# A change to a kernel

A Trainium2 kernel in raw Bass. Each change is traced through the code before it is run; then its result is given, and at the end why.

## The inputs

From the reference program:

~~~python
kernel_name = 'mk_prb_d4_jaxref_r8_2ae51d'
~~~

The reference program's inputs, by name, type and shape:

~~~text
L0_attn_x: float32 [16, 256, 128]
L0_attn_log_A: float32 [128, 64]
L0_attn_B_param: float32 [128, 64]
L0_attn_C_param: float32 [128, 64]
L0_attn_D_param: float32 [128]
L0_attn_log_dt: float32 [128]
L0_attn_ln_gamma: float32 [128]
L0_attn_ln_beta: float32 [128]
L0_attn_W_out: float32 [128, 128]
L0_attn_b_out: float32 [128]
L0_ffn_ln_scale: float32 [128]
L0_ffn_ln_bias: float32 [128]
L0_ffn_gate_w: float32 [8, 128]
L0_ffn_Wg: float32 [8, 128, 256]
L0_ffn_Wu: float32 [8, 128, 256]
L0_ffn_Wd: float32 [8, 256, 128]
L0_ffn_sWg: float32 [128, 256]
L0_ffn_sWu: float32 [128, 256]
L0_ffn_sWd: float32 [256, 128]
L1_attn_Wq: float32 [128, 128]
L1_attn_Wk: float32 [128, 128]
L1_attn_Wv: float32 [128, 128]
L1_attn_Wo: float32 [128, 128]
L1_attn_bo: float32 [128]
L1_ffn_w_gate: int32 [384, 128]
L1_ffn_w_up: int32 [384, 128]
L1_ffn_w_down: int32 [128, 384]
L2_attn_Wq: float32 [128, 128]
L2_attn_bq: float32 [128]
L2_attn_Wk: float32 [128, 128]
L2_attn_bk: float32 [128]
L2_attn_Wv: float32 [128, 128]
L2_attn_bv: float32 [128]
L2_attn_Wo: float32 [128, 128]
L2_attn_bo: float32 [128]
L2_ffn_w1_w: float32 [512, 128]
L2_ffn_w1_s: float32 [512]
L2_ffn_w2_w: float32 [512, 128]
L2_ffn_w2_s: float32 [512]
L2_ffn_h1_w: float32 [512, 512]
L2_ffn_h1_s: float32 [512]
L2_ffn_h2_w: float32 [512, 512]
L2_ffn_h2_s: float32 [512]
L2_ffn_w3_w: float32 [128, 512]
L2_ffn_w3_s: float32 [128]
L3_attn_Wq: float32 [128, 128]
L3_attn_Wk: float32 [128, 128]
L3_attn_Wv: float32 [128, 128]
L3_attn_Wo: float32 [128, 128]
L3_ffn_cn_w1: float32 [128, 128]
L3_ffn_cn_b1: float32 [128]
L3_ffn_cn_w2: float32 [128, 64]
L3_ffn_cn_b2: float32 [64]
L3_ffn_cn_w3: float32 [64, 32]
L3_ffn_cn_b3: float32 [32]
L3_ffn_cn_w4: float32 [32, 1]
L3_ffn_cn_b4: float32 [1]
L3_ffn_gc_w1: float32 [128, 64]
L3_ffn_gc_b1: float32 [64]
L3_ffn_gc_w2: float32 [64, 32]
L3_ffn_gc_b2: float32 [32]
L3_ffn_gc_w3: float32 [32, 1]
L3_ffn_gc_b3: float32 [1]
L3_ffn_adaptive_range: float32 [1]
~~~

## The kernel

This version passes the check below. Parts that the changes do not touch are left out, as marked.

~~~python
from collections import namedtuple
from contextlib import ExitStack
import concourse.bass as bass
from concourse import mybir
F32 = mybir.dt.float32
F16 = mybir.dt.float16
I32 = mybir.dt.int32
ALU = mybir.AluOpType
ACT = mybir.ActivationFunctionType
AX = mybir.AxisListType
P = 128
BATCH, SEQ, DM = 16, 256, 128
TILES = BATCH * SEQ // P
CHUNK = 512
NCH = BATCH * SEQ // CHUNK
TPC = CHUNK // P
NST = 64
NE = 8
# ... lines 19 to 76 left out
def layer0(k, ctx):
# ... lines 78 to 95 left out
    before, ones16 = sb("tokens_ahead", [P, P], F16), sb("ones16", [P, P], F16)
# ... lines 97 to 109 left out
    pr, first, second, tmp = (sb(f"gate_{n}", [P, TILES, NE]) for n in ("p", "first", "second", "tmp"))
# ... lines 111 to 122 left out
    kernel_rows, sums, y_bias = (a[:].rearrange("p t e -> p (t e)") for a in (pr, tmp, second))
# ... lines 124 to 185 left out
    def chunk(c):
        return sl(c * CHUNK, CHUNK)
    with nc.Block() as block:
        @block.sync
        def _(sp):
# ... lines 191 to 260 left out
            with sp.Fori(0, STEPS // TW - 1) as i:
# ... lines 262 to 305 left out
        def _(pool):
# ... lines 307 to 330 left out
            pool.memset(before[:], 1.0).then_inc(const, 1)
# ... lines 332 to 340 left out
            pool.affine_select(out=before[:], in_=before[:], compare_op=ALU.is_ge, fill=0.0, base=-1,
# ... lines 342 to 381 left out
        def _(act):
# ... lines 383 to 434 left out
            def copy_y(step):
                a, m = step
                act.wait_ge(c_mm, a * 2 + m + 1)
                if not isinstance(a, int) or a >= 1:
# ... lines 439 to 453 left out
            with act.Fori(0, NCH // 2 - 2) as i:
# ... lines 455 to 457 left out
            with act.Fori(0, (STEPS - NCH) // 2) as i:
                for m in range(2):
                    copy_y((i + NCH // 2, m))
            def rows_high(quad):
                a, r = quad
                act.wait_ge(q_turned, a * 4 + r + 1)
                if not isinstance(a, int) or a * 4 + r:
# ... lines 465 to 489 left out
        def _(pe):
# ... lines 491 to 544 left out
            def ranks():
# ... lines 546 to 548 left out
                pe.matmul(ahead, before[:], chosen[:], start=True, stop=True, skip_group_check=True)
                pe.matmul(totals, ones16[:], chosen[:], start=True, stop=True, skip_group_check=True).then_inc(rank_mm, 1)
            def product(bank, n, it, c):
                at = chunk(c)
# ... lines 553 to 618 left out
            with pe.Fori(0, NCH // TW) as i:
# ... lines 620 to 624 left out
            with pe.Fori(0, (STEPS - NCH) // TW) as i:
                for w in range(TW):
                    convolve((i + NCH // TW, w))
            def turn_rows(quad):
                a, r = quad
                pe.wait_ge(xg_in[r], a * 16 + 16)
                if not isinstance(a, int) or a * 4 + r:
# ... lines 632 to 680 left out
            with pe.Fori(0, 4) as j:
# ... lines 682 to 717 left out
        def _(dve):
# ... lines 719 to 799 left out
            def pick_second():
                link(dve.scalar_tensor_tensor(out=tmp[:], in0=first[:], scalar=-2.0, in1=pr[:], op0=ALU.mult, op1=ALU.add))
                pick(second, tmp, top[:, 1, :])
                dve.tensor_tensor(chosen[:].rearrange("p (t e) -> p t e", e=NE), first[:], second[:],
# ... lines 804 to 816 left out
            def slots():
# ... lines 818 to 839 left out
                for n, own in enumerate((first, second)):
# ... lines 841 to 871 left out
            def take(step):
                a, m = step
                if not isinstance(a, int) or a:
# ... lines 875 to 956 left out
            with dve.Fori(0, NCH // 2 - 1) as i:
# ... lines 958 to 963 left out
            with dve.Fori(0, (STEPS - NCH) // 2 - 1) as i:
# ... lines 965 to 974 left out
                quad_gated(of_four(q), of_four(q + 1) if q + 1 < QUADS else None)
                if q % 2 == 0 and q // 2 <= NCH:
                    residual(of_two(q // 2 - 1))
                    add_out(of_two(q // 2 - 1))
            for c in range(NCH):
                final_statistics(c)
ROWS = 4
HB = 3
class Heads:
    def __init__(self, k, tag, ctx):
        self.tag = tag
        self.qs, self.ks = k.stacked[tag]
        self.s_in = [k.sem(f"{tag}_sin{m}") for m in range(2)]
        self.v_set, self.blk_set = k.sem(f"{tag}_vs"), k.sem(f"{tag}_bs")
        self.stored = [k.sem(f"{tag}_st{m}") for m in range(HB)]
        self.hi = k.sb(f"{tag}_hi_sb", [P, HB, 2, CHUNK], F16, ctx=ctx)
        self.lo = k.sb(f"{tag}_lo_sb", [P, HB, 2, CHUNK], F16, ctx=ctx)
        self.qst = [k.sb(f"{tag}_qst{m}", [P, NG, SEQ], F16, ctx=ctx) for m in range(2)]
        self.kst = [k.sb(f"{tag}_kst{m}", [P, NG, SEQ], F16, ctx=ctx) for m in range(2)]
        self.qbl = [k.sb(f"{tag}_qbl{m}", [P, NG, 4, SEQ], F16, ctx=ctx) for m in range(2)]
        self.ksc = [k.sb(f"{tag}_ksc{m}", [P, NG, SEQ], F16, ctx=ctx) for m in range(2)]
        self.va = [k.sb(f"{tag}_va{m}", [P, 2, HEADS, 32], ctx=ctx) for m in range(2)]
    def of_batch(self, stack, b):
        return stack[:, :, sl(b, 1), :].rearrange("(g c) r b t -> (c r) g (b t)", g=NG)
    def pair_columns(self, m, u, first, end):
        heads = self.va[m][:].rearrange("p t (a u j) r -> p (t a) u j r", u=2, j=4)
        return heads[:, :, u, :, 16 * u + first:16 * u + end]
    def load_scores(self, sp, b, m):
        sp.dma_start(self.qst[m][:], self.of_batch(self.qs, b)).then_inc(self.s_in[m], 16)
        sp.dma_start(self.ksc[m][:], self.of_batch(self.ks, b)).then_inc(self.s_in[m], 16)
FeedForward = namedtuple("FeedForward", "pool pe act dve sp added parts_made")
Programs = namedtuple("Programs", "pool pe act dve sp")
Attend = namedtuple("Attend", "pool pe act dve sp p_ready cx_ready x_added")
Front = namedtuple("Front", "cleared pool pe act dve sp z_ready xT_ready lo_done v_done")
def front(k, at, z_out, wq, wk, wv, aggregated):
    nc, tag = k.nc, at.tag
    cleared, retired = k.sem(f"{tag}_cleared"), k.retired
    aggr_done, std_done, rstd_done = k.sem(f"{tag}_aggr"), k.sem(f"{tag}_std"), k.sem(f"{tag}_rstd")
    z_ready, turned, xT_ready = k.sem(f"{tag}_z"), k.sem(f"{tag}_turned"), k.sem(f"{tag}_xT")
    qk_mm, v_mm = k.sem(f"{tag}_qk"), k.sem(f"{tag}_v")
    hi_done, lo_done, v_done = k.sem(f"{tag}_hi"), k.sem(f"{tag}_lo"), k.sem(f"{tag}_vd")
    T_B, Q_B, K_B, V_B = (0, 1), (2, 3), (4, 5), (6, 7)
    mv, std, rstd = k.mv, k.std, k.rstd
    hi, lo, stored = at.hi, at.lo, at.stored
    def z_of(t):
        return k.z8[:, t % 8, :] if z_out is None else z_out[:, t, :]
    def pool_program(pool):
        for s in retired:
            pool.sem_clear(s)
        pool.sem_inc(cleared, 1)
    def pe_program(pe):
        def project(c):
            xc = k.xT[:, c * CHUNK:(c + 1) * CHUNK]
            pe.wait_ge(xT_ready, c + 1)
            for n, (bank, w) in enumerate(((Q_B[c % 2], wq), (K_B[c % 2], wk))):
                if c >= 2:
                    pe.wait_ge(lo_done, (c - 2) * 2 + n + 1)
                pe.matmul(k.ps[:, bank, :], w[:], xc, start=True, stop=True).then_inc(qk_mm, 1)
            if c >= 2:
                pe.wait_ge(v_done, c - 1)
            for t in range(TPC):
                ins = pe.matmul(k.ps[:, V_B[c % 2], t * P:t * P + P], k.xT[:, c * CHUNK + t * P:c * CHUNK + t * P + P],
                                wv[:], start=True, stop=True)
            ins.then_inc(v_mm, 1)
# ... lines 1039 to 1047 left out
    def act_program(act):
# ... lines 1049 to 1066 left out
    def dve_program(dve):
        if not aggregated:
            for n in range(TILES):
                dve.bn_aggr(mv[:, n, :], k.st[:, n, :]).then_inc(aggr_done, 1)
        dve.wait_ge(std_done, 1)
        dve.reciprocal(rstd[:], std[:]).then_inc(rstd_done, 1)
        dve.wait_ge(rstd_done, 1)
        def normalize(c):
            for t in range(c * TPC, c * TPC + TPC):
                if z_out is None and t >= 8:
                    dve.wait_ge(turned, t - 7)
                dve.tensor_scalar(z_of(t), k.x[:, t, :], mv[:, t, 0:1], rstd[:, t:t + 1],
                                  ALU.subtract, ALU.mult).then_inc(z_ready, 1)
        def low_parts(c):
            for n, bank in enumerate((Q_B[c % 2], K_B[c % 2])):
                dve.wait_ge(hi_done, c * 2 + n + 1)
                if c >= HB:
                    dve.wait_ge(stored[c % HB], c // HB * 64)
                dve.tensor_tensor(lo[:, c % HB, n, :], k.ps[:, bank, :], hi[:, c % HB, n, :],
                                  ALU.subtract).then_inc(lo_done, 1)
        for c in range(NCH):
            normalize(c)
            if c >= 2:
                low_parts(c - 2)
            if c == 4:
                for m in range(2):
                    dve.memset(at.va[m][:], 0.0).then_inc(at.v_set, 1)
            if c == 6:
                dve.wait_ge(at.v_set, 2)
                for m in range(2):
                    for u in range(2):
                        dve.memset(at.pair_columns(m, u, HD, HD + 1), 1.0).then_inc(at.v_set, 1)
        low_parts(NCH - 2)
        low_parts(NCH - 1)
# ... lines 1101 to 1119 left out
    return Front(cleared, pool_program, pe_program, act_program, dve_program, sp_program, z_ready, xT_ready, lo_done, v_done)
def attend(k, at, first, wo, bo, st, later=None, prepare=None, filling=None, ahead=None):
# ... lines 1122 to 1147 left out
    def opening(batch):
        return isinstance(batch[0], int) and batch[0] == 0
    def closing(batch):
        return batch is not None and isinstance(batch[0], int) and batch[0] == BATCH // 2 - 1
# ... lines 1152 to 1156 left out
    def steps(engine, step):
# ... lines 1158 to 1161 left out
        with engine.Fori(0, BATCH // 2 - 2) as j:
# ... lines 1163 to 1166 left out
    def sp_program(sp):
# ... lines 1168 to 1185 left out
        def step(new, mid, old, done):
            if new is not None and not isinstance(new[0], int):
                load_scores(new)
            if mid is not None:
                b = b_of(mid)
                load_k(mid)
                if isinstance(b, int) and b < 2:
# ... lines 1193 to 1200 left out
    def pool_program(pool):
# ... lines 1202 to 1230 left out
    def pe_program(pe):
# ... lines 1232 to 1241 left out
        def scores(batch, g):
# ... lines 1243 to 1246 left out
            if opening(batch) or (batch[0] == 1 if isinstance(batch[0], int) else False) and batch[1] == 0 and g == 0:
# ... lines 1248 to 1266 left out
        def scores_T(batch, g, block):
# ... lines 1268 to 1272 left out
            elif m == 0 and n < 6:
# ... lines 1274 to 1300 left out
        def turn_values(batch, max_copied):
# ... lines 1302 to 1306 left out
            for qt in range(2):
                for pair in range(2):
                    at = (qt * 2 + pair) * P
                    ins = pe.transpose(k.ps[:, CT_B, at:at + P], cx[:, batch[1], pair, qt * P:qt * P + P], k.ident[:])
# ... lines 1311 to 1324 left out
        def step(new, mid, old, done):
            ahead = closing(old)
            for g in range(NG):
# ... lines 1328 to 1341 left out
                if mid is not None and g == 0 and not opening(mid):
                    turn_max(mid, mid == (1, 0) if isinstance(mid[0], int) else False)
# ... lines 1344 to 1346 left out
                if done is not None:
                    if g == 1:
                        turn_values(done, mid is not None)
                    elif g == 2:
                        turn_back(done)
                    elif g == 3:
# ... lines 1353 to 1365 left out
    def act_program(act):
# ... lines 1367 to 1369 left out
        def step(new, mid, old, done):
            def turned_back(g):
                if g == 0 and mid is not None:
                    b = b_of(mid)
                    act.wait_ge(mt_mm, b + 2)
                    if not (isinstance(b, int) and b == 0):
# ... lines 1376 to 1401 left out
    def dve_program(dve):
# ... lines 1403 to 1405 left out
        def maxima(batch, g):
            b = b_of(batch)
            if g == 0 and not (isinstance(b, int) and b < 2):
# ... lines 1409 to 1413 left out
        def copy_values(batch, pair):
            b = b_of(batch)
            dve.wait_ge(pv_mm, NG + 1 + b * NG + pair * 2 + 2)
            if pair == 0:
                dve.wait_ge(ct_mm, b + 1)
            dve.tensor_copy(cx[:, batch[1], pair, :], k.ps[:, PV_B, 0:SEQ]).then_inc(cx_ready, 1)
# ... lines 1420 to 1428 left out
        def add_output(batch):
            b = b_of(batch)
            dve.wait_ge(o_mm, b + 2)
            if bo is not None and isinstance(b, int) and b == 0:
# ... lines 1433 to 1436 left out
        def step(new, mid, old, done):
            if ahead is not None and new is None and mid is not None:
                ahead.low_part(dve)
            for g in range(NG):
                if new is not None:
                    maxima(new, g)
                if done is not None:
                    if g == 0:
                        copy_values(done, 1)
                    elif g == 1:
                        normalize(done)
                    elif g == 3:
# ... lines 1449 to 1451 left out
                if g == 3 and new is not None:
                    b = b_of(new)
                    dve.wait_ge(s_free, 1 + b * NG + NG)
                    second = mx[:, new[1], 1, :]
                    dve.tensor_tensor(second, second, mx[:, new[1], 2, :], ALU.min).then_inc(neg_ready, 1)
        steps(dve, step)
    return Attend(pool_program, pe_program, act_program, dve_program, sp_program, p_ready, cx_ready, x_added)
# ... lines 1459 to 1499 left out
def ffn1(k, own, attention, later, norm, st):
# ... lines 1501 to 1503 left out
    down_mm, added, stats_done = k.sem("f1_down"), k.sem("f1_add"), k.sem("f1_stats")
# ... lines 1505 to 1509 left out
    def passes(engine, gated, down, after):
        gated((0, 0), (0, 1))
        last = NCH // 2 - 1
        with engine.Fori(0, last - 1) as j:
# ... lines 1514 to 1530 left out
    def pool_program(pool):
# ... lines 1532 to 1542 left out
    def pe_program(pe):
        def gated(c, following):
            i = c[0] * 2 + c[1]
            if isinstance(i, int) and i == 0:
# ... lines 1547 to 1549 left out
                pe.wait_ge(h_ready, i * KT1 + t + 1)
                own.products(pe, t, c[1])
        def down(c):
            i = c[0] * 2 + c[1]
            pe.wait_ge(h_ready, KT1 + i * KT1 + KT1)
            pe.wait_ge(added, i + 1)
            pe.wait_ge(attention.x_added, 1 + BATCH)
            for t in range(TPC):
                for kt in range(KT1):
                    ins = pe.matmul(k.ps[:, 6 + c[1], t * P:t * P + P], h[:, c[1], kt, t * P:t * P + P], wd[:, kt, :],
                                    start=(kt == 0), stop=(kt == KT1 - 1))
            ins.then_inc(down_mm, 1)
        def after(place):
            if place == 2:
                pe.wait_ge(sg_ready, (NCH - 1) * KT1 + 1)
                norm.turn(pe, 0, 0, 0)
        passes(pe, gated, down, after)
    def act_program(act):
        def high_part(c):
            act.activation(xh[:, c[1], :], k.xT[:, sl((c[0] * 2 + c[1]) * CHUNK, CHUNK)], ACT.Copy).then_inc(xh_done, 1)
        def gated(c, following):
            i = c[0] * 2 + c[1]
            for t in range(KT1):
                act.wait_ge(gate_mm, i * KT1 + t + 1)
                act.wait_ge(h_ready, i * KT1 + t + 1)
                act.activation(sg[:, t, :], k.ps[:, t, :], ACT.Silu).then_inc(sg_ready, 1)
                if t == 0 and following is not None:
                    high_part(following)
        def after(place):
            if place == 0:
                norm.deviation(act, 0)
            elif place == 2:
                norm.high_part(act, 0, 0)
            elif place == 3:
                norm.deviation(act, 1)
        passes(act, gated, lambda c: None, after)
    def dve_program(dve):
        dve.sem_inc(h_ready, KT1)
        dve.sem_inc(added, 2)
        def low_part(c):
            i = c[0] * 2 + c[1]
            dve.wait_ge(xh_done, i + 1)
            dve.tensor_tensor(xl[:, c[1], :], k.xT[:, sl(i * CHUNK, CHUNK)], xh[:, c[1], :],
                              ALU.subtract).then_inc(xl_done, 1)
        def gated(c, following):
            i = c[0] * 2 + c[1]
            dve.wait_ge(added, i + 1)
            for t in range(KT1):
                dve.wait_ge(sg_ready, i * KT1 + t + 1)
                dve.wait_ge(up_mm, i * KT1 + t + 1)
                dve.tensor_tensor(h[:, c[1], t, :], sg[:, t, :], k.ps[:, KT1 + t, :], ALU.mult).then_inc(h_ready, 1)
                if t == 0 and following is not None:
                    low_part(following)
        def down(c):
            i = c[0] * 2 + c[1]
            dve.wait_ge(down_mm, i + 1)
            xs = k.x[:, sl(i * TPC, TPC), :]
            dve.tensor_tensor(xs, xs, k.ps[:, 6 + c[1], :].rearrange("p (t c) -> p t c", c=P),
                              ALU.add).then_inc(added, 1)
            dve.wait_ge(added, i + 3)
            for t in range(TPC):
                dve.bn_stats(k.st[:, sl(i * TPC + t, 1), :], k.x[:, sl(i * TPC + t, 1), :]).then_inc(stats_done, 1)
            if isinstance(i, int):
                aggregate(i * TPC, TPC)
        def aggregate(first, tiles):
            dve.wait_ge(stats_done, first + tiles)
            for t in range(first, first + tiles):
                dve.bn_aggr(k.mv[:, t, :], k.st[:, t, :]).then_inc(norm.aggregated, 1)
        def after(place):
            if place == 0:
                aggregate(0, TILES // 2)
            elif place == 1:
                norm.reciprocals(dve, 0)
                norm.normalize(dve, 0, 0)
            elif place == 2:
                norm.low_part(dve, 0, 0)
            elif place == 3:
                norm.reciprocals(dve, 1)
        passes(dve, gated, down, after)
    return FeedForward(pool_program, pe_program, act_program, dve_program, sp_program, added, parts_made)
HID2 = 512
KT2 = HID2 // P
WIN = 3
class Norm:
    def __init__(self, k):
        self.k = k
        self.aggregated, self.std_done, self.rstd_done = k.sem("n2_aggr"), k.sem("n2_std"), k.sem("n2_rstd")
        self.z_ready, self.turned, self.hi_done, self.lo_done = (k.sem(f"n2_{n}") for n in ("z", "turned", "hi", "lo"))
    def place(self, ctx):
        self.xh, self.xl = (self.k.sb(f"f2_x_{n}", [P, BATCH * SEQ], F16, ctx=ctx) for n in ("hi", "lo"))
    def tiles(self, half):
        return slice(half * TILES // 2, (half + 1) * TILES // 2)
    def deviation(self, act, half):
        at = self.tiles(half)
        act.wait_ge(self.aggregated, (half + 1) * TILES // 2)
        act.activation(self.k.std[:, at], self.k.mv[:, at, 1], ACT.Sqrt, bias=self.k.eps[:, 0:1]).then_inc(self.std_done, 1)
    def reciprocals(self, dve, half):
        at = self.tiles(half)
        dve.wait_ge(self.std_done, half + 1)
        dve.reciprocal(self.k.rstd[:, at], self.k.std[:, at]).then_inc(self.rstd_done, 1)
        dve.wait_ge(self.rstd_done, half + 1)
    def normalize(self, dve, c, m):
        k = self.k
        dve.wait_ge(self.turned, TPC * c + TPC)
        for t in range(TPC):
            at = sl(c * TPC + t, 1)
            dve.tensor_scalar(k.z8[:, m * TPC + t, :], k.x[:, at, :].rearrange("p a d -> p (a d)"),
                              k.mv[:, at, 0:1].rearrange("p a d -> p (a d)"), k.rstd[:, at],
                              ALU.subtract, ALU.mult).then_inc(self.z_ready, 1)
    def turn(self, pe, c, bank, m):
# ... lines 1660 to 1671 left out
def layer2(k, norm, before, kk, v, st):
    nc, w, xh, xl = k.nc, k.w, norm.xh, norm.xl
# ... lines 1674 to 1702 left out
    def pool_program(pool):
        pool.memset(kk[:, :, 0:WIN - 1], 0.0).then_inc(prep, 1)
# ... lines 1705 to 1707 left out
        for c in range(NCH):
            pool.wait_ge(norm.z_ready, c * TPC + TPC)
            xc = k.x[:, c * TPC:c * TPC + TPC, :]
            pool.tensor_tensor(xc, xc, w["a2bo"][:].unsqueeze(1).to_broadcast([P, TPC, DM]),
                               ALU.add).then_inc(scaled, 1)
    def pe_program(pe):
        pe.sem_inc(s_mm, 3)
        pe.sem_inc(b_mm, 4)
        pe.sem_inc(c_mm, 4)
        pe.sem_inc(d_mm, 1)
        pe.wait_ge(before.parts_made, 1 + len(L2_SPLIT))
        def chunk(i, m, last):
            at = sl(i * CHUNK, CHUNK)
            def product(bank, hi, lo, x_hi, x_lo, first, last):
                pe.matmul(k.ps[:, bank, :], hi, x_hi, start=first, stop=False)
                pe.matmul(k.ps[:, bank, :], hi, x_lo, start=False, stop=False)
                return pe.matmul(k.ps[:, bank, :], lo, x_hi, start=False, stop=last)
            def from_x(bank, name, t):
                hi, lo = (part[name][:, t * P:t * P + P] for part in (k.w_hi, k.w_lo))
                return product(bank, hi, lo, xh[:, at], xl[:, at], True, True)
            def hidden(name, h_hi, h_lo, t, kt):
                hi, lo = (part[name][:, kt, t * P:t * P + P] for part in (k.w_hi, k.w_lo))
                return product(t, hi, lo, h_hi[:, kt, :], h_lo[:, kt, :], kt == 0, kt == KT2 - 1)
            def gate_up(t):
                if t < 2:
                    pe.wait_ge(g2_done, i * 4 + 4)
                else:
                    pe.wait_ge(h_ready, 2 + i * 4 + t - 1)
                from_x(t % 2, "w1", t).then_inc(a_mm, 1)
                from_x(2 + t % 2, "w2", t).then_inc(a_mm, 1)
            pe.wait_ge(norm.lo_done, i + 1)
            pe.wait_ge(d_ready, i + 1)
            from_x(W_B[0], "a2q", 0).then_inc(q_mm, 1)
            pe.wait_ge(before.added, 2 + NCH)
            from_x(W_B[1], "a2k", 0).then_inc(q_mm, 1)
            gate_up(0)
            gate_up(1)
            from_x(W_B[2], "a2v", 0).then_inc(q_mm, 1)
            gate_up(2)
            gate_up(3)
            def head_sums():
                pe.wait_ge(copied, i * 3 + 3)
                for j in range(WIN):
                    pe.wait_ge(pj_lo_done, i * 3 + j + 1)
                    pe.matmul(k.ps[:, W_B[j], :], k.heads16[:], pj_hi[:, j, :], start=True, stop=False)
                    pe.matmul(k.ps[:, W_B[j], :], k.heads16[:], pj_lo[:, j, :], start=False,
                              stop=True).then_inc(s_mm, 1)
            ORDER = [(t, kt) for t in (0, 1) for kt in range(KT2 - 1)] + [(0, KT2 - 1), (1, KT2 - 1)]
            ORDER += [(t, kt) for t in (2, 3) for kt in range(KT2)]
            for n, (t, kt) in enumerate(ORDER):
                if n == 2 * KT2:
                    head_sums()
                    if not last:
                        pe.wait_ge(x_added, i + 1)
                        norm.turn(pe, i + 1, OUT_B, 1 - m)
                if kt == 0 and t < 2:
                    pe.wait_ge(h_ready, 2 + i * 4 + 3 + t)
                pe.wait_ge(lo1_done, i * 4 + kt + 1)
                ins = hidden("h1", h1_hi, h1_lo, t, kt)
                if kt == KT2 - 1:
                    ins.then_inc(b_mm, 1)
            for t, kt in ORDER:
                pe.wait_ge(lo2_done, i * 4 + max(t, kt) + 1)
                ins = hidden("h2", h2_hi, h2_lo, t, kt)
                if kt == KT2 - 1:
                    ins.then_inc(c_mm, 1)
            pe.wait_ge(scaled, 1)
            pe.wait_ge(x_added, i + 1)
            if not last:
                pe.wait_ge(norm.lo_done, i + 2)
            for kt in range(KT2):
                pe.wait_ge(g2_done, 4 + i * 4 + kt + 1)
                for t in range(TPC):
                    pe.matmul(k.ps[:, OUT_B, t * P:t * P + P], h3[:, kt, t * P:t * P + P], w["w3"][:, kt, :],
                              start=(kt == 0 and t == 0), stop=False, skip_group_check=True)
            pe.wait_ge(y_ready, 1 + i + 1)
            for t in range(TPC):
                ins = pe.matmul(k.ps[:, OUT_B, t * P:t * P + P], y[:, t * P:t * P + P], w["a2o"][:],
                                start=False, stop=True, skip_group_check=True)
            ins.then_inc(d_mm, 1)
        with pe.Fori(0, NCH // 2 - 1) as pair:
            for m in range(2):
                chunk(pair * 2 + m, m, False)
        for m in range(2):
            chunk(NCH - 2 + m, m, m == 1)
    def act_program(act):
        act.sem_inc(g2_done, 4)
        act.wait_ge(prep, 2)
        def chunk(i, m, last):
            def take(n, dst, b):
                act.wait_ge(q_mm, i * 3 + n + 1)
                act.activation(dst, bank(W_B[n]), ACT.Identity, bias=w[b][:, 0:1]).then_inc(copied, 1)
            def silu(t):
                act.wait_ge(a_mm, i * 8 + 2 * t + 1)
                act.wait_ge(h_ready, i * 4 + t + 1)
                act.activation(sg[:, t % 2, :], k.ps[:, t % 2, :], ACT.Silu,
                               scale=w["s1"][:, t:t + 1]).then_inc(sg_ready, 1)
            def high_part(t):
                act.wait_ge(h_ready, 2 + i * 4 + t + 1)
                act.wait_ge(b_mm, i * 4 + 4)
                act.activation(h1_hi[:, t, :], h1[:, t, :], ACT.Copy).then_inc(hi1_done, 1)
            act.activation(spare[:], k.eps[0:1, 0:1], ACT.Silu)
            act.wait_ge(pj_ready, i * 3 + 3)
            take(0, q[:], "a2bq")
            take(1, kk[:, :, WIN - 1:], "a2bk")
            silu(0)
            silu(1)
            act.wait_ge(y_ready, i + 1)
            take(2, v[:, :, WIN - 1:], "a2bv")
            high_part(0)
            silu(2)
            high_part(1)
            silu(3)
            high_part(2)
            high_part(3)
            for j in range(WIN):
                act.wait_ge(pj_ready, 3 + i * 3 + j + 1)
                act.activation(pj_hi[:, j, :], pj[:, j].rearrange("p b t -> p (b t)"), ACT.Copy
                               ).then_inc(pj_hi_done, 1)
            act.wait_ge(s_mm, 3 + i * 3 + 1)
            act.wait_ge(d_ready, i + 1)
            act.activation(mx[:], bank(W_B[0]), ACT.Copy).then_inc(m_cp, 1)
            if not last:
                norm.high_part(act, i + 1, OUT_B)
            for t in range(KT2):
                act.wait_ge(b_mm, 4 + i * 4 + t + 1)
                act.wait_ge(c_mm, i * 4 + 4)
                act.activation(h2[:, t, :], k.ps[:, t, :], ACT.Gelu, scale=w["hs1"][:, t:t + 1]).then_inc(g1_done, 1)
                act.activation(h2_hi[:, t, :], k.ps[:, t, :], ACT.Gelu,
                               scale=w["hs1"][:, t:t + 1]).then_inc(hi2_done, 1)
            act.wait_ge(d_ready, 1 + i + 1)
            act.activation(e[:], e[:], ACT.Exp, scale=scale).then_inc(e_ready, 1)
            for t in range(KT2):
                act.wait_ge(c_mm, 4 + i * 4 + t + 1)
                act.wait_ge(d_mm, i + 1)
                act.activation(h3[:, t, :], k.ps[:, t, :], ACT.Gelu, scale=w["hs2"][:, t:t + 1]).then_inc(g2_done, 1)
        with act.Fori(0, NCH // 2 - 1) as pair:
            for m in range(2):
                chunk(pair * 2 + m, m, False)
        for m in range(2):
            chunk(NCH - 2 + m, m, m == 1)
    def dve_program(dve):
        dve.sem_inc(pj_ready, 3)
        dve.sem_inc(h_ready, 2)
        dve.sem_inc(d_ready, 1)
        dve.sem_inc(y_ready, 1)
        dve.sem_inc(x_added, 1)
        dve.wait_ge(prep, 2)
        def chunk(i, m, last):
            n = 0
            def link(ins):
                nonlocal n
                n += 1
                ins.then_inc(tail_step, 1)
                dve.wait_ge(tail_step, i * TLS + n)
            def gated(t):
                dve.wait_ge(sg_ready, i * 4 + t + 1)
                dve.wait_ge(a_mm, i * 8 + 2 * t + 2)
                dve.scalar_tensor_tensor(out=h1[:, t, :], in0=k.ps[:, 2 + t % 2, :], scalar=w["s2"][:, t:t + 1],
                                         in1=sg[:, t % 2, :], op0=ALU.mult, op1=ALU.mult).then_inc(h_ready, 1)
            def low_part1(t):
                dve.wait_ge(hi1_done, i * 4 + t + 1)
                dve.tensor_tensor(h1_lo[:, t, :], h1[:, t, :], h1_hi[:, t, :], ALU.subtract).then_inc(lo1_done, 1)
            def low_part2(t):
                dve.wait_ge(g1_done, i * 4 + t + 1)
                dve.wait_ge(hi2_done, i * 4 + t + 1)
                dve.tensor_tensor(h2_lo[:, t, :], h2[:, t, :], h2_hi[:, t, :], ALU.subtract).then_inc(lo2_done, 1)
            dve.wait_ge(b_mm, i * 4 + 4)
            gated(0)
            gated(1)
            low_part1(0)
            gated(2)
            low_part1(1)
            gated(3)
            low_part1(2)
            low_part1(3)
            dve.wait_ge(copied, i * 3 + 2)
            dve.wait_ge(s_mm, i * 3 + 3)
            for j in range(WIN):
                dve.tensor_tensor(pj[:, j], q[:], shifted(kk, j), ALU.mult).then_inc(pj_ready, 1)
            for j in range(WIN):
                dve.wait_ge(pj_hi_done, i * 3 + j + 1)
                dve.tensor_tensor(pj_lo[:, j, :], pj[:, j].rearrange("p b t -> p (b t)"), pj_hi[:, j, :],
                                  ALU.subtract).then_inc(pj_lo_done, 1)
            if not last:
                norm.normalize(dve, i + 1, 1 - m)
            dve.wait_ge(m_cp, i + 1)
            dve.wait_ge(s_mm, 3 + i * 3 + 3)
            for j in (1, 2):
                dve.tensor_tensor(mx[:, :, j:], mx[:, :, j:], bank(W_B[j])[:, :, j:], ALU.max).then_inc(mx_step, 1)
                dve.wait_ge(mx_step, i * MXS + j)
            for j in range(WIN):
                ins = dve.tensor_tensor(e[:, j], bank(W_B[j]), mx[:], ALU.subtract)
            ins.then_inc(d_ready, 1)
            if not last:
                norm.low_part(dve, i + 1, OUT_B)
            dve.wait_ge(c_mm, i * 4 + 4)
            for t in range(KT2):
                low_part2(t)
            dve.wait_ge(e_ready, i + 1)
            dve.memset(e[:, 1, :, 0:1], 0.0)
            link(dve.memset(e[:, 2, :, 0:2], 0.0))
            link(dve.tensor_tensor(den[:], e[:, 0], e[:, 1], ALU.add))
            link(dve.tensor_tensor(den[:], den[:], e[:, 2], ALU.add))
            link(dve.reciprocal(rden[:], den[:]))
            for j in range(WIN):
                link(dve.tensor_tensor(e[:, j], e[:, j], shifted(v, j), ALU.mult))
            link(dve.tensor_tensor(e[:, 0], e[:, 0], e[:, 1], ALU.add))
            link(dve.tensor_tensor(e[:, 0], e[:, 0], e[:, 2], ALU.add))
            dve.wait_ge(d_mm, i + 1)
            link(dve.tensor_tensor(y[:].rearrange("p (b t) -> p b t", b=2), e[:, 0], rden[:], ALU.mult))
            dve.sem_inc(y_ready, 1)
            assert n == TLS
            dve.wait_ge(d_mm, 1 + i + 1)
            dve.wait_ge(scaled, 1 + i + 1)
            xs = k.x[:, sl(i * TPC, TPC), :]
            dve.tensor_tensor(xs, xs, k.ps[:, OUT_B, :].rearrange("p (t c) -> p t c", c=P),
                              ALU.add).then_inc(x_added, 1)
            dve.wait_ge(x_added, 1 + i + 1)
            for t in range(TPC):
                dve.bn_stats(k.st[:, sl(i * TPC + t, 1), :], k.x[:, sl(i * TPC + t, 1), :])
        with dve.Fori(0, NCH // 2 - 1) as pair:
            for m in range(2):
                chunk(pair * 2 + m, m, False)
        for m in range(2):
            chunk(NCH - 2 + m, m, m == 1)
    return Programs(pool_program, pe_program, act_program, dve_program, None)
def layer2_weights(k, c, weight, everywhere, column):
    d = k.dram
    for n in "qkvo":
        weight(c, "a2" + n, [P, DM], d[f"a2{n}T"])
    for n in "qkv":
        column(c, "a2b" + n, d["L2_attn_b" + n])
    everywhere(c, "a2bo", d["L2_attn_bo"])
    everywhere(c, "s3", d["L2_ffn_w3_s"])
    weight(c, "heads", [P, P], d["head_blocks"])
    for n in ("w1", "w2"):
        weight(c, n, [P, HID2], d[f"f2_{n}T"])
    for n, s in (("s1", "w1_s"), ("s2", "w2_s"), ("hs1", "h1_s"), ("hs2", "h2_s")):
        weight(c, n, [P, KT2], d[f"f2_{s}"])
    for n in ("h1", "h2"):
        weight(c, n, [P, KT2, HID2], d[f"f2_{n}T"].rearrange("(t p) o -> p t o", p=P))
    weight(c, "w3", [P, KT2, DM], d["f2_w3T"].rearrange("(t p) o -> p t o", p=P))
L2_SPLIT = ("a2q", "a2k", "a2v", "w1", "w2", "h1", "h2")
def layer2_parts(k, c):
    k.heads16 = k.sb("w_heads16", [P, P], F16, ctx=c)
    for part, name in ((k.w_hi, "hi"), (k.w_lo, "lo")):
        for n in L2_SPLIT:
            part[n] = k.sb(f"w_{name}_{n}", list(k.w[n].shape), F16, ctx=c)
CYCLES = 3
GROUPS = 2
GC = NCH // GROUPS
GT = GC * TPC
class Coupling:
    def __init__(self, k, ctx):
        G = range(GROUPS)
        self.k = k
        self.l1_mm, self.l2_mm, self.l3_mm = ([k.sem(f"c_l{n}_mm{g}") for g in G] for n in (1, 2, 3))
        self.l4_mm, self.t_mm = [k.sem(f"c_l4_mm{g}") for g in G], [k.sem(f"c_t_mm{g}") for g in G]
# ... lines 1967 to 1974 left out
    def chunk(self, g, c):
        return self.k.xT[:, (g * GC + c) * CHUNK:(g * GC + c + 1) * CHUNK]
    def layer1_product(self, pe, g, y, c):
        if y:
            pe.wait_ge(self.back_done[g], (y - 1) * GC + c + 1)
        pe.matmul(self.bank(g, c), self.k.w["cw1"][:], self.chunk(g, c), start=True, stop=True).then_inc(self.l1_mm[g], 1)
# ... lines 1981 to 2018 left out
def coupling(k, net, attention, z, st):
    nc, w = k.nc, k.w
    G = range(GROUPS)
    beta, bank, chunk = k.beta, net.bank, net.chunk
# ... lines 2023 to 2038 left out
    def pe_program(pe):
# ... lines 2040 to 2079 left out
        def half(g, y, other, other_y):
# ... lines 2081 to 2083 left out
            for c in range(GC):
# ... lines 2085 to 2090 left out
                elif c == 2:
# ... lines 2092 to 2097 left out
    def act_program(act):
# ... lines 2099 to 2120 left out
        def copy_back(g, y, c):
            act.wait_ge(t_mm[g], y * GC + c + 1)
            act.activation(chunk(g, c), bank(g, c), ACT.Copy).then_inc(back_done[g], 1)
        def half(g, y, other, other_y):
# ... lines 2125 to 2127 left out
            for c in range(GC):
# ... lines 2129 to 2134 left out
                elif c == 2:
# ... lines 2136 to 2141 left out
    def dve_program(dve):
        def betas():
            dve.wait_ge(net.net_act, 3)
            dve.tensor_scalar(beta[:], net.t3[:], 0.7, None, ALU.mult).then_inc(beta_made, 1)
            dve.wait_ge(beta_made, 1)
            dve.tensor_scalar(beta[:], beta[:], w["ar"][:, 0:1], 0.1, ALU.mult, ALU.add).then_inc(beta_made, 1)
            dve.wait_ge(beta_made, 2)
            dve.tensor_scalar(k.nbeta[:], beta[:], -1.0, None, ALU.mult).then_inc(beta_made, 1)
            dve.wait_ge(beta_made, 3)
            dve.wait_ge(net.prepared, 4)
        def factors(g, y):
            dve.wait_ge(tanh_done[g], y + 1)
            for s, (alpha, b) in enumerate(((k.alpha, beta), (k.nalpha, k.nbeta), (k.alpha, beta))):
                dve.scalar_tensor_tensor(out=cs[g][:, :, s].rearrange("p (b h) -> p b h", h=2),
                                         in0=tn[g][:].rearrange("p (b h) -> p b h", h=2), scalar=alpha[:, 0:1],
                                         in1=b[:, g * 2 * GC:(g + 1) * 2 * GC].unsqueeze(2).to_broadcast([P, 2 * GC, 2]),
                                         op0=ALU.mult, op1=ALU.add).then_inc(factor[g], 1)
            dve.wait_ge(factor[g], y * 3 + 3)
        def twisted(g, y, h):
            at, own = slice(g * GT + h * HT, g * GT + h * HT + HT), slice(h * HT, h * HT + HT)
            for dst, src, s in ((0, 64, 0), (64, 0, 1)):
                dve.tensor_tensor(prod[g][:, own, dst:dst + 64].rearrange("p n (s d) -> p n s d", s=2),
                                  z[:, at, src:src + 64].rearrange("p n (s d) -> p n s d", s=2),
                                  cs[g][:, own, s:s + 2].unsqueeze(3).to_broadcast([P, HT, 2, 32]),
                                  ALU.mult).then_inc(turned[g], 1)
            dve.wait_ge(turned[g], y * 4 + h * 2 + 2)
            if y == LAST:
                dve.wait_ge(x_plus[g], 1)
                dve.tensor_tensor(k.x[:, at, :], k.x[:, at, :], prod[g][:, own, :], ALU.add).then_inc(x_final, 1)
            else:
                dve.tensor_tensor(z[:, at, :], z[:, at, :], prod[g][:, own, :], ALU.add).then_inc(out_ready[g], 1)
        betas()
        for y in range(CYCLES):
            for g in G:
                factors(g, y)
                for h in range(2):
                    twisted(g, y, h)
    def pool_program(pool):
# ... lines 2180 to 2190 left out
    return Programs(pool_program, pe_program, act_program, dve_program, sp_program)
# ... lines 2192 to 2258 left out
def layer1(k, l2):
# ... lines 2260 to 2265 left out
        for dst, from_dram in weights:
            sp.dma_start(dst, from_dram).then_inc(arrived, 16)
    def last_weights(sp):
        arrived, weights = k.late[3]
        for dst, from_dram in weights:
            sp.dma_start(dst, from_dram).then_inc(arrived, 16)
        for keys in range(2):
            set_stacked_rows(sp, k, "at3", keys, rows_set)
        sp.wait_ge(rows_set, 32)
        sp.wait_ge(arrived, 16 * len(weights))
    with ExitStack() as a:
        at = Heads(k, "at1", a)
        k.v = k.sb("v_all1", [P, TILES, DM], ctx=a)
        first = front(k, at, None, w["a1q"], w["a1k"], w["a1v"], True)
        made = k.sem("f1_weights_made")
        chunk = FirstChunk(k, at, made)
        attention = attend(k, at, first, w["a1o"], w["a1bo"], a, next_weights, lambda pool: dequantize(pool, k, made),
                           chunk, chunk)
    rows_set = k.sem("stacked_rows_set3")
    norm = Norm(k)
    k.sb("f1_x_parts", [P, 4, CHUNK], F16, ctx=l2)
    layer2_parts(k, l2)
    norm.place(l2)
    kk, v = (k.sb(f"w_{n}_sb", [P, 2, WIN - 1 + SEQ], ctx=l2) for n in "kv")
    with ExitStack() as st:
        gated = ffn1(k, chunk, attention, last_weights, norm, st)
    second = layer2(k, norm, gated, kk, v, l2)
    with k.nc.Block() as block:
        @block.gpsimd
        def _(pool):
            first.pool(pool)
            pool.wait_ge(first.cleared, 1)
            attention.pool(pool)
            gated.pool(pool)
            second.pool(pool)
        @block.tensor
        def _(pe):
            first.pe(pe)
            pe.wait_ge(first.cleared, 1)
            attention.pe(pe)
            gated.pe(pe)
            second.pe(pe)
        @block.scalar
        def _(act):
            first.act(act)
            act.wait_ge(first.cleared, 1)
            attention.act(act)
            gated.act(act)
            second.act(act)
        @block.vector
        def _(dve):
            first.dve(dve)
            dve.wait_ge(first.cleared, 1)
            attention.dve(dve)
            dve.sem_inc(norm.turned, TPC)
            gated.dve(dve)
            second.dve(dve)
        @block.sync
        def _(sp):
            first.sp(sp)
            sp.wait_ge(first.cleared, 1)
            attention.sp(sp)
            gated.sp(sp)
def build(nc, dram, out):
    with ExitStack() as ctx:
        k = Program(nc, ctx, dram, out)
        k.ps = ctx.enter_context(nc.psum_tensor("banks", [P, 8, 512], F32))
        k.x = k.sb("x_res", [P, TILES, DM])
        k.xT = k.sb("xnT", [P, BATCH * SEQ])
        k.ident, k.shifted16 = k.sb("ident", [P, P]), k.sb("shifted_ident16", [P, P + 2 * SHIFT], F16)
        k.mask_qk = k.sb("mask_qk", [P, 2, P], F16)
        k.eps = k.sb("eps", [P, 1])
        k.zero16 = k.sb("zero16", [P, ZEROS], F16)
        k.st, k.mv = k.sb("ln_stats", [P, TILES, 6]), k.sb("ln_mv", [P, TILES, 2])
        k.std, k.rstd, k.z8 = k.sb("ln_std", [P, TILES]), k.sb("ln_rstd", [P, TILES]), k.sb("ln_z", [P, 8, DM])
        k.kpad = nc.dram_tensor("kernel_padded", (DM, KPAD), F32).ap()
        k.yT = nc.dram_tensor("conv_out", (DM, TILES, P), F32).ap()
        k.stacked = {tag: tuple(nc.dram_tensor(f"{tag}_{n}_stacked", (P, ROWS, BATCH, SEQ), F16).ap() for n in "qk")
                     for tag in ("at1", "at3")}
        k.w, k.loads, k.w_hi, k.w_lo = {}, [], {}, {}
        def weight(c, name, shape, src, dt=F32):
            k.w[name] = k.sb("w_" + name, shape, dt, ctx=c)
            k.loads.append((k.w[name][:], src))
        def column(c, name, src):
            weight(c, name, [P, 1], src.rearrange("(p a) -> p a", a=1))
        def everywhere(c, name, src):
            weight(c, name, [P, DM], bass.AP(tensor=src.tensor, offset=src.offset, ap=[[0, P], [1, DM]]))
        k.late = {}
# ... lines 2354 to 2417 left out
~~~

## The check

Each version is built for the chip and then run in the instruction-level simulator with its race detector on. The run must end, and the outputs must be finite and agree with the reference within bounds. A version can fail by a data race, a semaphore race, a deadlock, NaN or inf, wrong values, a read of memory that it has not written, or a refusal by the build. The simulator fills memory that was never written with NaN and refuses most reads of bytes that still belong to an earlier tile. The race detector takes semaphore waits and drains, with what follows from them, as order. Queue order serves between TensorE's matmuls and transposes, except in the row-tile case below; on another engine it does not order a compute instruction's write after an earlier compute instruction's read, whatever the distance. It also counts as data races, when nothing orders them, two engines on one PSUM bank and 32-partition quadrant, reads included; two matmuls from different row tiles of one tiling mode into one bank and quadrant; and two Pool instructions in which different Q7 cores both read or both write the same 16 partitions, the cores being counted from each operand's start partition. A wait on an engine's compute instruction covers its earlier compute instructions. Most reads of SBUF or PSUM bytes last written under another tensor's name are refused, padding included.

## Change 1, to the kernel above

~~~diff
--- before.py
+++ after.py
@@ -2295,6 +2295,8 @@
         def _(pool):
             first.pool(pool)
             pool.wait_ge(first.cleared, 1)
+            pool.memset(kk[:, :, :], 0.0)
+            pool.memset(v[:, :, :], 0.0)
             attention.pool(pool)
             gated.pool(pool)
             second.pool(pool)
~~~

### Trace

1. One hunk, in `layer1`'s gpsimd function. It adds `pool.memset(kk[:, :, :], 0.0)` and `pool.memset(v[:, :, :], 0.0)` after `pool.wait_ge(first.cleared, 1)` and before `attention.pool(pool)`. Buffers: `w_k_sb` and `w_v_sb`, each `[P, 2, WIN - 1 + SEQ]` = [128, 2, 258] F32, 2064 bytes per partition. No semaphore increment is attached, and no PSUM is touched.

2. Legality. Both are SBUF writes of F32 from partition 0 on Pool, and `layer2` already issues `pool.memset(kk[:, :, 0:WIN - 1], 0.0)`. The name `v` here is the local tensor from the `kk, v = ...` line, not `k.v`. The build has no visible reason to refuse.

3. Who owns these bytes at that time? `kk` and `v` are allocated in `l2` after the block `with ExitStack() as a:` has closed. That block held `Heads(k, "at1", a)`, `k.v` and `attend`'s buffers, so its space is free again when `kk` and `v` are placed. Yet the programs built inside it, `first` and `attention`, run in the same `nc.Block()` as `gated` and `second`. Overlap in space is therefore legal only because of order in time. The body of `k.sb` is left out, so the placement is taken to be the ordinary stack one that the `ctx` arguments suggest.

4. Offsets from the common base, for the later owners:
   - `f1_x_parts` is 4*512*2 = 4096.
   - `w_heads16` is 256.
   - One half of the split weights is 3*256 + 2*1024 + 2*4096 = 11008, so two are 22016.
   - `norm.place` is 2*4096*2 = 16384.
   - The sum is 42752, so `kk` is [42752, 44816) and `v` is about [44816, 46880).

5. Offsets for the earlier owners in `Heads`. The pattern `(g c) r b t -> (c r) g (b t)` with ROWS = 4 and 128 partitions gives c = 32 and NG = 4.
   - `hi` and `lo` are 6144 each, reaching 12288.
   - `qst` is 2*2048 and `kst` 2*2048, reaching 20480.
   - `qbl` is 2*8192, reaching 36864.
   - `ksc` is 2*2048, reaching 40960.
   - `va` with HEADS = 16 is 2*16*32*4 = 4096 each: va[0] is [40960, 45056) and va[1] is [45056, 49152).

   On this sum `kk` lies in va[0], and `v` straddles va[0] and va[1]. HEADS is in a left-out line; 16 follows from four groups of four. A shift of some kilobytes would still land in `ksc`, `va` or `k.v`, all live in `first` or `attention`.

6. When does Pool reach the memsets? `first.pool` only clears the `retired` semaphores and does `pool.sem_inc(cleared, 1)`. The wait on `first.cleared` is then met by Pool's own increment, so nothing from DVE, ACT or PE holds Pool back. The memsets run near the start of the block.

7. What does DVE do to the same bytes? In `front`'s `dve_program`, at c == 4: `dve.memset(at.va[m][:], 0.0).then_inc(at.v_set, 1)` for m = 0 and 1. At c == 6 the ones columns follow. DVE's wait on `first.cleared` comes only after `first.dve(dve)` returns. Even that wait would cover only Pool work before the increment, and the new memsets come after it.

8. Is there another path that orders them? The memsets raise nothing themselves. A later Pool increment in `attention.pool` would cover them only for a waiter on it, while the va memsets precede every such wait in DVE's program. In the other direction, Pool waits on no `v_set` before the memsets. The write of zeros by Pool and the write of zeros by DVE are unordered. Equal values do not matter to the race detector.

9. Other places. If the Pool writes happen to land first, the va memsets rewrite the whole of va[0] and va[1], so the later reads would see va's own data. A refused read is thus less likely to come first. Later, `layer2` fills `kk` columns 0 and 1 again on Pool, and ACT fills the rest through `take`. The zeros bring no benefit, and no deadlock follows since no count changed. The two new memsets touch disjoint bytes from the same start partition, so the Q7 cores do not clash.

10. Weighing. The unordered writes to `va` bytes exist on every schedule and come early in layer 1. Wrong values or a refused read would need Pool to be late. The left-out `k.sb` is the only doubt. The forecast is a data race between the Pool memsets of `kk` and `v` and the DVE memsets of `at.va`.

Verdict before the run: it fails with a data race (chance of passing: 4 in 100).

### Result

The version failed with a data race.

~~~text
RaceCondition: Single-core race (core 0)
WRITE(at1_va0) without proper synchronization with prior op WRITE(w_k_sb) which is Pool instruction #188, but this WRITE is only synchronized with Pool instructions through #187.
Prior Instruction I-4746 :  PL Memset wait:S[at1_cleared]>=1 out=[dt.float32@w_k_sb_set:[[516, 128], [1, 516]]] mode=Const constant=0 
Current Instruction I-8661 : DVE Memset out=[dt.float32@at1_va0_set:[[1024, 128], [1, 1024]]] mode=Const constant=0  update:S[at1_vs]++1
~~~

## Trying a fix

Step 7 of the trace holds the fault: I-4746, Pool instruction #188, zeroes w_k_sb, and I-8661 on DVE then zeroes at1_va0 knowing Pool only through #187. Both fills must follow attention's last use, yet precede the increments of prep.

~~~diff
--- before.py
+++ after.py
@@ -2296,8 +2296,9 @@
             first.pool(pool)
             pool.wait_ge(first.cleared, 1)
-            pool.memset(kk[:, :, :], 0.0)
-            pool.memset(v[:, :, :], 0.0)
             attention.pool(pool)
             gated.pool(pool)
+            pool.wait_ge(attention.x_added, 1 + BATCH)
+            pool.memset(kk[:, :, WIN - 1:], 0.0)
+            pool.memset(v[:, :, WIN - 1:], 0.0)
             second.pool(pool)
         @block.tensor
~~~

The wait for 1 + BATCH, which PE also makes in ffn1, puts attention's DVE, PE and load work before both fills. ACT's first writes wait for prep, which follows them on Pool. Columns 0 and 1 stay with layer2's own fills, likely for v too, so no bytes are written twice on Pool. The remaining risk is a left-out owner of these bytes within ffn1, or a left-out source of prep; both look unlikely. Chance of passing: 87 in 100.

The patched version passed the check.

The run confirms that both fills are ordered there (not run on a chip). The patch cures the fault; whether `gated.pool` alone gives enough order was not tested. It gives up the early place and columns 0 and 1: `layer2` fills those of `kk` in a printed line, while those of `v` are a guess at left-out lines, as is the forecast's reach of `x_added` over load work.

## Why change 1 failed

The check's rule decides: two engines' writes to shared bytes need a semaphore wait that orders them, even when both write zeros. Before the change, `layer2` cleared the two leading `kk` columns on Pool only after `attention.pool` and `gated.pool`, whose waits are not printed.

A chip is exposed too. The Trainium skill's architecture page says engines run in parallel and unsynchronized access to one memory is a real hazard. Zeros landing late would erase the ones columns in `va` (not run).

The trace in hindsight. Steps 6 and 7 decided it, and they hold. Steps 3 to 5 rested on the left-out `k.sb` and on an inferred HEADS. The message settles HEADS = 16, since 1024 elements is 2*16*32, and settles that `w_k_sb` shares bytes with `at1_va0`. It names only that pair; the overlap of `v` with va[0] and va[1] stays likely. The patched version moves both fills behind the last use of `va`, and its pass agrees with this reading.

To carry over. When a write is added in, or moved to, an earlier phase in raw Bass, find which tensors of an already closed allocation stack share its bytes, and check that a semaphore wait or a drain orders the write against every engine still using them.
